# A change to a kernel

A Trainium2 kernel in Tile for eight cores. Each change is traced through the code before it is run; then its result is given, and at the end why.

## The inputs

From the reference program:

~~~python
kernel_name = 'mk_macaron_d1_jaxref_r8_86c20f'
~~~

The reference program's inputs, by name, type and shape, before any split over the cores:

~~~text
L0_attn_x: bfloat16 [4, 512, 512]
L0_attn_Wqkv: bfloat16 [512, 384]
L0_attn_bqkv: bfloat16 [384]
L0_attn_Wo: bfloat16 [128, 512]
L0_attn_bo: bfloat16 [512]
L0_ffn_router_w: bfloat16 [512, 16]
L0_ffn_router_b: bfloat16 [16]
L0_ffn_router_bias: bfloat16 [16]
L0_ffn_ew1: bfloat16 [16, 512, 128]
L0_ffn_eb1: bfloat16 [16, 128]
L0_ffn_ew2: bfloat16 [16, 512, 128]
L0_ffn_eb2: bfloat16 [16, 128]
L0_ffn_ew3: bfloat16 [16, 128, 512]
L0_ffn_eb3: bfloat16 [16, 512]
L0_ffn_sw1: bfloat16 [512, 256]
L0_ffn_sb1: bfloat16 [256]
L0_ffn_sw2: bfloat16 [512, 256]
L0_ffn_sb2: bfloat16 [256]
L0_ffn_sw3: bfloat16 [256, 512]
L0_ffn_sb3: bfloat16 [512]
~~~

## The kernel

This version passes the check below.

~~~python
import concourse.bass as bass
from concourse import mybir
from concourse.libnrt import ArmIdentity, get_dma_mask_from_physical, logical_to_physical_core_id
from concourse.masks import make_identity
BF = mybir.dt.bfloat16
F32 = mybir.dt.float32
U32 = mybir.dt.uint32
ALU = mybir.AluOpType
ACT = mybir.ActivationFunctionType
AX = mybir.AxisListType
ET = mybir.EngineType
E = 16
D = 512
NEXP = 16
def input_shard_spec():
    return {"L0_attn_x": (("core_a", "core_b"), "hbm", None)}
def kernel(tc, ins, outs):
    nc = tc.nc
    out = outs[0]
    g = {k[3:]: v for k, v in ins.items()}
    with (
        tc.sbuf_pool(name="const", bufs=1) as cp,
        tc.sbuf_pool(name="work", bufs=2) as wp,
        tc.sbuf_pool(name="big", bufs=1) as bp,
        tc.psum_pool(name="ps", bufs=2) as pp,
    ):
        x0 = bp.tile([128, 2, D], BF, name="x0")
        nc.sync.dma_start(out=x0[:], in_=g["attn_x"][0, :, :].rearrange("(p j) d -> p j d", j=2))
        rw = cp.tile([128, 4, E], BF, name="rw")
        nc.scalar.dma_start(out=rw[:], in_=g["ffn_router_w"][:, :].rearrange("(p k) e -> p k e", k=4))
        rows = cp.tile([1, 16 + 384], BF, name="rows")
        nc.scalar.dma_start(out=rows[:, 0:16], in_=g["ffn_router_b"][:].unsqueeze(0))
        nc.scalar.dma_start(out=rows[:, 16:400], in_=g["attn_bqkv"][:].unsqueeze(0))
        rbias = cp.tile([128, E], BF, name="rbias")
        nc.gpsimd.dma_start(out=rbias[:], in_=g["ffn_router_bias"][:].partition_broadcast(128))
        sw1 = cp.tile([128, 4, 256], BF, name="sw1")
        sw2 = cp.tile([128, 4, 256], BF, name="sw2")
        sw3 = cp.tile([128, 2, D], BF, name="sw3")
        nc.sync.dma_start(out=sw1[:], in_=g["ffn_sw1"][:, :].rearrange("(p k) i -> p k i", k=4))
        nc.sync.dma_start(out=sw2[:], in_=g["ffn_sw2"][:, :].rearrange("(p k) i -> p k i", k=4))
        nc.sync.dma_start(out=sw3[:], in_=g["ffn_sw3"][:, :].rearrange("(p k) i -> p k i", k=2))
        sb = cp.tile([128, 2, 2], BF, name="sb")
        nc.scalar.dma_start(out=sb[:, 0, :], in_=g["ffn_sb1"][:].rearrange("(p k) -> p k", k=2))
        nc.scalar.dma_start(out=sb[:, 1, :], in_=g["ffn_sb2"][:].rearrange("(p k) -> p k", k=2))
        eb12 = cp.tile([16, 2, 128], BF, name="eb12")
        nc.scalar.dma_start(out=eb12[:, 0, :], in_=g["ffn_eb1"][:, :])
        nc.scalar.dma_start(out=eb12[:, 1, :], in_=g["ffn_eb2"][:, :])
        b3 = cp.tile([17, D], BF, name="b3")
        nc.scalar.dma_start(out=b3[0:16, :], in_=g["ffn_eb3"][:, :])
        nc.scalar.dma_start(out=b3[16:17, :], in_=g["ffn_sb3"][:].unsqueeze(0))
        wqkv = cp.tile([128, 4, 384], BF, name="wqkv")
        nc.gpsimd.dma_start(out=wqkv[:], in_=g["attn_Wqkv"][:, :].rearrange("(p k) i -> p k i", k=4))
        wo = cp.tile([128, D], BF, name="wo")
        nc.gpsimd.dma_start(out=wo[:], in_=g["attn_Wo"][:, :])
        bo = cp.tile([128, D], BF, name="bo")
        nc.gpsimd.dma_start(out=bo[:], in_=g["attn_bo"][:].partition_broadcast(128))
        w1, w2, w3 = [], [], []
        NCH = 4
        for c in range(4):
            for nm, lst in (("ew1", w1), ("ew2", w2)):
                t = cp.tile([128, NCH, 4, 128], BF, name=f"{nm}_{c}")
                nc.sync.dma_start(out=t[:], in_=g["ffn_" + nm][c * NCH:(c + 1) * NCH, :, :].rearrange("e (p k) i -> p e k i", k=4))
                lst += [t[:, i] for i in range(NCH)]
            t = cp.tile([128, NCH, D], BF, name=f"ew3_{c}")
            nc.sync.dma_start(out=t[:], in_=g["ffn_ew3"][c * NCH:(c + 1) * NCH, :, :].rearrange("e p d -> p e d"))
            w3 += [t[:, i] for i in range(NCH)]
        ident = cp.tile([128, 128], BF, name="ident")
        make_identity(nc, ident[:])
        ones = cp.tile([128, 256], BF, name="ones")
        nc.vector.memset(ones[:], 1.0)
        mhalf = cp.tile([128, 2], F32, name="mhalf")
        nc.vector.memset(mhalf[:], -0.5)
        iota = cp.tile([128, E], F32, name="iota")
        nc.gpsimd.iota(iota[:], pattern=[[1, E]], base=0, channel_multiplier=0, allow_small_or_imprecise_dtypes=True)
        gT = cp.tile([17, 256], BF, name="gT")
        nc.vector.memset(gT[:], 1.0)
        bps = pp.tile([128, 2, E], F32, name="bps", tag="misc")
        for i in range(2):
            nc.tensor.matmul(bps[:, i, :], eb12[:, i, :], ident[0:16, 0:16], start=True, stop=True)
        b12 = cp.tile([128, 2, E], F32, name="b12")
        nc.vector.tensor_copy(b12[:], bps[:])
        qps = pp.tile([128, 2], F32, name="qps", tag="misc")
        for i in range(2):
            nc.tensor.matmul(qps[:, i:i + 1], rows[0:1, 16 + 128 * i:16 + 128 * (i + 1)], ones[0:1, 0:1], start=True, stop=True)
        qkb = cp.tile([128, 2], F32, name="qkb")
        scale = 128 ** -0.5
        nc.vector.tensor_scalar(qkb[:, 0:1], qps[:, 0:1], scale, None, ALU.mult)
        nc.vector.tensor_copy(qkb[:, 1:2], qps[:, 1:2])
        def layernorm_T(xt, nm):
            xT = wp.tile([128, 4, 256], BF, name="xT", tag="xT")
            mv = wp.tile([128, 2, 2], F32, name="mv", tag="mv")
            for j in range(2):
                st = wp.tile([128, 6], F32, name="st", tag="st")
                nc.vector.bn_stats(st[:], xt[:, j, :])
                nc.vector.bn_aggr(mv[:, j, :], st[:])
            ve = wp.tile([128, 2], F32, name="ve", tag="ve")
            nc.vector.tensor_scalar(ve[:], mv[:, :, 1], 1e-5, None, ALU.add)
            rstd = wp.tile([128, 2], F32, name="rstd", tag="rstd")
            nc.gpsimd.tensor_tensor(rstd[:], ve[:], mhalf[:], ALU.pow)
            for j in range(2):
                xn = wp.tile([128, D], BF, name="xn", tag="xn")
                nc.vector.tensor_scalar(xn[:], xt[:, j, :], mv[:, j, 0:1], rstd[:, j:j + 1], ALU.subtract, ALU.mult)
                tp = pp.tile([128, 4, 128], BF, name="tp", tag="misc")
                xv = xn[:].rearrange("t (p k) -> t k p", k=4)
                for k in range(4):
                    nc.tensor.transpose(tp[:, k, :], xv[:, k, :], ident[:])
                if j == 0:
                    nc.vector.tensor_copy(xT[:, :, j * 128:(j + 1) * 128], tp[:])
                else:
                    nc.scalar.copy(xT[:, :, j * 128:(j + 1) * 128], tp[:])
            return xT
        def ffn(xt, xT, xo):
            lp = pp.tile([128, 2, E], F32, name="lp", tag="misc")
            for j in range(2):
                for k in range(4):
                    nc.tensor.matmul(lp[:, j, :], xT[:, k, j * 128:(j + 1) * 128], rw[:, k, :], start=(k == 0), stop=False)
                nc.tensor.matmul(lp[:, j, :], ones[0:1, 0:128], rows[0:1, 0:16], start=False, stop=True)
            nmx = wp.tile([128, 2], F32, name="nmx", tag="nmx")
            nc.vector.tensor_reduce(nmx[:], lp[:], AX.X, ALU.max, negate=True)
            ex = wp.tile([128, 2, E], F32, name="ex", tag="ex")
            sm = wp.tile([128, 2], F32, name="sm", tag="sm")
            for j in range(2):
                nc.scalar.activation(ex[:, j, :], lp[:, j, :], ACT.Exp, bias=nmx[:, j:j + 1], accum_out=sm[:, j:j + 1])
            rs = wp.tile([128, 2], F32, name="rs", tag="rs")
            nc.vector.reciprocal(rs[:], sm[:])
            gate = wp.tile([128, 2, E], BF, name="gate", tag="gate")
            for j in range(2):
                sc = wp.tile([128, E], F32, name="sc", tag="sc")
                nc.vector.scalar_tensor_tensor(sc[:], ex[:, j, :], rs[:, j:j + 1], rbias[:], ALU.mult, ALU.add)
                m8 = wp.tile([128, 8], F32, name="m8", tag="m8")
                nc.vector.max(m8[:], sc[:])
                i8 = wp.tile([128, 8], U32, name="i8", tag="i8")
                nc.vector.max_index(i8[:], m8[:], sc[:])
                f2 = wp.tile([128, 2], F32, name="f2", tag="f2")
                nc.vector.tensor_copy(f2[:], i8[:, 0:2])
                eq = wp.tile([128, E], F32, name="eq", tag="eq")
                nc.vector.tensor_scalar(eq[:], iota[:], f2[:, 0:1], None, ALU.is_equal)
                mk = wp.tile([128, E], F32, name="mk", tag="mk")
                nc.vector.scalar_tensor_tensor(mk[:], iota[:], f2[:, 1:2], eq[:], ALU.is_equal, ALU.add)
                nc.vector.tensor_tensor(gate[:, j, :], mk[:], sc[:], ALU.mult)
            gp = pp.tile([16, 256], BF, name="gp", tag="misc")
            for j in range(2):
                nc.tensor.transpose(gp[:, j * 128:(j + 1) * 128], gate[:, j, :], ident[:])
            nc.vector.tensor_copy(gT[0:16, :], gp[:])
            yp = [pp.tile([128, D], F32, name=f"yp{j}", tag=f"yp{j}", bufs=1) for j in range(2)]
            units = [("s", i) for i in range(2)] + [("e", i) for i in range(NEXP)]
            for u, (kind, i) in enumerate(units):
                hp = pp.tile([128, 2, 256], F32, name="hp", tag="hp")
                for m in range(2):
                    for k in range(4):
                        if kind == "s":
                            w = (sw1, sw2)[m][:, k, :].rearrange("p (q s) -> p s q", s=2)[:, i, :]
                        else:
                            w = (w1, w2)[m][i][:, k, :]
                        nc.tensor.matmul(hp[:, m, :], w, xT[:, k, :], start=(k == 0), stop=(k == 3))
                bb = (sb[:, 0, i:i + 1], sb[:, 1, i:i + 1]) if kind == "s" else (b12[:, 0, i:i + 1], b12[:, 1, i:i + 1])
                s = wp.tile([128, 256], BF, name="s", tag="s")
                nc.scalar.activation(s[:], hp[:, 0, :], ACT.Silu, bias=bb[0])
                h = wp.tile([128, 256], BF, name="h", tag="h")
                nc.vector.scalar_tensor_tensor(h[:], hp[:, 1, :], bb[1], s[:], ALU.add, ALU.mult)
                if kind == "e":
                    gb = pp.tile([128, 256], F32, name="gb", tag="misc")
                    nc.tensor.matmul(gb[:], ident[0:16, i:i + 1].to_broadcast([16, 128]), gT[0:16, :], start=True, stop=True)
                    hg = wp.tile([128, 256], BF, name="hg", tag="hg")
                    nc.vector.tensor_tensor(hg[:], h[:], gb[:], ALU.mult)
                    h, w = hg, w3[i]
                else:
                    w = sw3[:, i, :]
                for j in range(2):
                    nc.tensor.matmul(yp[j][:], h[:, j * 128:(j + 1) * 128], w, start=(u == 0), stop=False)
            for j in range(2):
                nc.tensor.matmul(yp[j][:], gT[:, j * 128:(j + 1) * 128], b3[:], start=False, stop=True)
                nc.vector.scalar_tensor_tensor(xo[:, j, :], yp[j][:], 0.5, xt[:, j, :], ALU.mult, ALU.add)
        x1 = bp.tile([128, 2, D], F32, name="x1")
        ffn(x0, layernorm_T(x0, "a"), x1)
        xT = layernorm_T(x1, "b")
        x1b = bp.tile([128, 2, D], F32, name="x1b")
        for j in range(2):
            nc.gpsimd.tensor_tensor(x1b[:, j, :], x1[:, j, :], bo[:], ALU.add)
        qT = bp.tile([128, 256], BF, name="qT")
        kv = [bp.tile([128, 512], BF, name=f"kv{i}") for i in range(2)]
        hp = pp.tile([128, 2, 256], F32, name="hp", tag="hp")
        for m in range(2):
            for k in range(4):
                nc.tensor.matmul(hp[:, m, :], wqkv[:, k, m * 128:(m + 1) * 128], xT[:, k, :], start=(k == 0), stop=(k == 3))
        vp = pp.tile([128, 2, 128], F32, name="vp", tag="misc")
        for j in range(2):
            for k in range(4):
                nc.tensor.matmul(vp[:, j, :], xT[:, k, j * 128:(j + 1) * 128], wqkv[:, k, 256:384], start=(k == 0), stop=False)
            nc.tensor.matmul(vp[:, j, :], ones[0:1, 0:128], rows[0:1, 16 + 256:16 + 384], start=False, stop=True)
        nc.vector.tensor_scalar(kv[0][:, 0:256], hp[:, 1, :], qkb[:, 1:2], None, ALU.add)
        nc.scalar.activation(qT[:], hp[:, 0, :], ACT.Identity, bias=qkb[:, 0:1], scale=scale)
        nc.vector.tensor_copy(kv[0][:, 256:512], vp[:].rearrange("p j d -> p (j d)"))
        gath = bp.tile([128, 7, 2 * D], BF, name="gath")
        with tc.collective(replica_groups=[list(range(8))], shared_outs=[kv[1][:], gath[:]], sems=2) as cc:
            recv, recv2 = cc.sems
            for arm in tc.SwitchCoreId([ET.Pool], n=128):
                me = arm.logical % 8
                peer = logical_to_physical_core_id(arm.logical - me + (me ^ 1), 0)
                mask = get_dma_mask_from_physical(arm.pa.phys, peer)
                cc.remote_dma(kv[1][:], kv[0][:], remote_sem=recv, pid=peer % 8, routing_id=arm.pa.rid, dma_engine_mask=mask)
                cc.wait_inc(recv, bin(mask).count("1"), acquire=[kv[1][:]])
            pT = bp.tile([128, 4, 256], BF, name="pT")
            rsum = wp.tile([128, 2], F32, name="rsum", tag="rsum")
            for j in range(2):
                sp = pp.tile([128, 512], F32, name="sp", tag="hp")
                for h in range(2):
                    nc.tensor.matmul(sp[:, h * 256:(h + 1) * 256], qT[:, j * 128:(j + 1) * 128], kv[h][:, 0:256], start=True, stop=True)
                nm = wp.tile([128, 1], F32, name="nm", tag="nm")
                nc.vector.tensor_reduce(nm[:], sp[:], AX.X, ALU.max, negate=True)
                p = wp.tile([128, 512], BF, name="p", tag="p")
                nc.scalar.activation(p[:], sp[:], ACT.Exp, bias=nm[:], accum_out=rsum[:, j:j + 1])
                tp = pp.tile([128, 4, 128], BF, name="tp", tag="misc")
                for k in range(4):
                    nc.tensor.transpose(tp[:, k, :], p[:, k * 128:(k + 1) * 128], ident[:])
                nc.vector.tensor_copy(pT[:, :, j * 128:(j + 1) * 128], tp[:])
            rinv = wp.tile([128, 2], F32, name="rinv", tag="rinv")
            nc.vector.reciprocal(rinv[:], rsum[:])
            op = pp.tile([128, 256], F32, name="op", tag="misc")
            for k in range(4):
                nc.tensor.matmul(op[:], kv[k // 2][:, 256 + (k % 2) * 128:256 + (k % 2 + 1) * 128], pT[:, k, :], start=(k == 0), stop=(k == 3))
            oT = bp.tile([128, 256], BF, name="oT")
            nc.vector.tensor_copy(oT[:], op[:])
            x2 = bp.tile([128, 2, D], F32, name="x2")
            for j in range(2):
                ap = pp.tile([128, 512], F32, name="ap", tag="hp")
                nc.tensor.matmul(ap[:], oT[:, j * 128:(j + 1) * 128], wo[:], start=True, stop=True)
                nc.vector.scalar_tensor_tensor(x2[:, j, :], ap[:], rinv[:, j:j + 1], x1b[:, j, :], ALU.mult, ALU.add)
            res = bp.tile([128, 2, D], BF, name="res")
            ffn(x2, layernorm_T(x2, "c"), res)
            for arm in tc.SwitchCoreId([ET.Pool], n=128):
                me = arm.logical % 8
                base = arm.logical - me
                root = logical_to_physical_core_id(base, 0)
                if me:
                    mask = get_dma_mask_from_physical(arm.pa.phys, root)
                    cc.remote_dma(gath[:, me - 1, :], res[:].rearrange("p j d -> p (j d)"), remote_sem=recv2, pid=root % 8, routing_id=arm.pa.rid, dma_engine_mask=mask)
                else:
                    n = sum(bin(get_dma_mask_from_physical(logical_to_physical_core_id(base + r, 0), root)).count("1") for r in range(1, 8))
                    cc.wait_inc(recv2, n, acquire=[gath[:]])
        pid = nc.sync.partition_id()
        o = out[:, :, :].rearrange("b (h p j) d -> (b h) p (j d)", h=2, j=2)
        nc.sync.dma_start(out=o[0], in_=res[:].rearrange("p j d -> p (j d)"), cond=(pid == 0))
        nc.sync.dma_start(out=o[1:8].rearrange("r p f -> p r f"), in_=gath[:], cond=(pid == 0))
~~~

## The check

Each version is built for the chip and then run in the instruction-level simulator with its race detector on. The run must end, and the outputs must be finite and agree with the reference within bounds. A version can fail by a data race, a semaphore race, a deadlock, NaN or inf, wrong values, a read of memory that it has not written, or a refusal by the build. The simulator fills memory that was never written with NaN and refuses most reads of bytes that still belong to an earlier tile. Tile gives a tile its slot at its first write; tiles of one tag take their slots in the order in which the code first writes them, while other ready work may be reordered; a deadlock over slots is found when the kernel is built.

## Change 1, to the kernel above

~~~diff
--- before.py
+++ after.py
@@ -1,7 +1,8 @@
 import concourse.bass as bass
 from concourse import mybir
 from concourse.libnrt import ArmIdentity, get_dma_mask_from_physical, logical_to_physical_core_id
-from concourse.masks import make_identity
+import ml_dtypes
+import numpy as np
 BF = mybir.dt.bfloat16
 F32 = mybir.dt.float32
 U32 = mybir.dt.uint32
@@ -11,7 +12,7 @@
 ET = mybir.EngineType
 E = 16
 D = 512
-NEXP = 16
+NBASE = 2
 def input_shard_spec():
     return {"L0_attn_x": (("core_a", "core_b"), "hbm", None)}
 def kernel(tc, ins, outs):
@@ -24,128 +25,161 @@
         tc.sbuf_pool(name="big", bufs=1) as bp,
         tc.psum_pool(name="ps", bufs=2) as pp,
     ):
-        x0 = bp.tile([128, 2, D], BF, name="x0")
-        nc.sync.dma_start(out=x0[:], in_=g["attn_x"][0, :, :].rearrange("(p j) d -> p j d", j=2))
+        x0 = [bp.tile([128, D], BF, name=f"x0_{j}") for j in range(2)]
+        xv = g["attn_x"][0, :, :].rearrange("(p j) d -> j p d", j=2)
+        rbias = cp.tile([128, E], BF, name="rbias")
+        nc.gpsimd.dma_start(out=rbias[:], in_=g["ffn_router_bias"][:].partition_broadcast(128))
+        for j in range(2):
+            nc.sync.dma_start(out=x0[j][:], in_=xv[j])
+        cst = np.zeros((128, 145), dtype=np.float32)
+        cst[:, :128] = np.eye(128)
+        cst[:, 128:144] = np.arange(16)
+        cst[:, 144] = np.arange(128)
+        ident = cp.tile([128, 145], BF, name="ident")
+        nc.scalar.dma_start(out=ident[:], in_=nc.inline_tensor(cst.astype(ml_dtypes.bfloat16), name="cst")[:, :])
+        nc.scalar.preload_act_table_set("exp_and_others")
         rw = cp.tile([128, 4, E], BF, name="rw")
         nc.scalar.dma_start(out=rw[:], in_=g["ffn_router_w"][:, :].rearrange("(p k) e -> p k e", k=4))
         rows = cp.tile([1, 16 + 384], BF, name="rows")
-        nc.scalar.dma_start(out=rows[:, 0:16], in_=g["ffn_router_b"][:].unsqueeze(0))
-        nc.scalar.dma_start(out=rows[:, 16:400], in_=g["attn_bqkv"][:].unsqueeze(0))
-        rbias = cp.tile([128, E], BF, name="rbias")
-        nc.gpsimd.dma_start(out=rbias[:], in_=g["ffn_router_bias"][:].partition_broadcast(128))
+        nc.gpsimd.dma_start(out=rows[:, 0:16], in_=g["ffn_router_b"][:].unsqueeze(0))
         sw1 = cp.tile([128, 4, 256], BF, name="sw1")
         sw2 = cp.tile([128, 4, 256], BF, name="sw2")
         sw3 = cp.tile([128, 2, D], BF, name="sw3")
         nc.sync.dma_start(out=sw1[:], in_=g["ffn_sw1"][:, :].rearrange("(p k) i -> p k i", k=4))
         nc.sync.dma_start(out=sw2[:], in_=g["ffn_sw2"][:, :].rearrange("(p k) i -> p k i", k=4))
-        nc.sync.dma_start(out=sw3[:], in_=g["ffn_sw3"][:, :].rearrange("(p k) i -> p k i", k=2))
         sb = cp.tile([128, 2, 2], BF, name="sb")
-        nc.scalar.dma_start(out=sb[:, 0, :], in_=g["ffn_sb1"][:].rearrange("(p k) -> p k", k=2))
-        nc.scalar.dma_start(out=sb[:, 1, :], in_=g["ffn_sb2"][:].rearrange("(p k) -> p k", k=2))
+        nc.gpsimd.dma_start(out=sb[:, 0, :], in_=g["ffn_sb1"][:].rearrange("(p k) -> p k", k=2))
+        nc.gpsimd.dma_start(out=sb[:, 1, :], in_=g["ffn_sb2"][:].rearrange("(p k) -> p k", k=2))
         eb12 = cp.tile([16, 2, 128], BF, name="eb12")
-        nc.scalar.dma_start(out=eb12[:, 0, :], in_=g["ffn_eb1"][:, :])
-        nc.scalar.dma_start(out=eb12[:, 1, :], in_=g["ffn_eb2"][:, :])
+        nc.gpsimd.dma_start(out=eb12[:, 0, :], in_=g["ffn_eb1"][:, :])
+        nc.gpsimd.dma_start(out=eb12[:, 1, :], in_=g["ffn_eb2"][:, :])
+        nc.gpsimd.dma_start(out=sw3[:], in_=g["ffn_sw3"][:, :].rearrange("(p k) i -> p k i", k=2))
         b3 = cp.tile([17, D], BF, name="b3")
-        nc.scalar.dma_start(out=b3[0:16, :], in_=g["ffn_eb3"][:, :])
-        nc.scalar.dma_start(out=b3[16:17, :], in_=g["ffn_sb3"][:].unsqueeze(0))
+        nc.gpsimd.dma_start(out=b3[0:16, :], in_=g["ffn_eb3"][:, :])
+        nc.gpsimd.dma_start(out=b3[16:17, :], in_=g["ffn_sb3"][:].unsqueeze(0))
         wqkv = cp.tile([128, 4, 384], BF, name="wqkv")
         nc.gpsimd.dma_start(out=wqkv[:], in_=g["attn_Wqkv"][:, :].rearrange("(p k) i -> p k i", k=4))
+        nc.gpsimd.dma_start(out=rows[:, 16:400], in_=g["attn_bqkv"][:].unsqueeze(0))
         wo = cp.tile([128, D], BF, name="wo")
         nc.gpsimd.dma_start(out=wo[:], in_=g["attn_Wo"][:, :])
         bo = cp.tile([128, D], BF, name="bo")
         nc.gpsimd.dma_start(out=bo[:], in_=g["attn_bo"][:].partition_broadcast(128))
-        w1, w2, w3 = [], [], []
-        NCH = 4
-        for c in range(4):
-            for nm, lst in (("ew1", w1), ("ew2", w2)):
-                t = cp.tile([128, NCH, 4, 128], BF, name=f"{nm}_{c}")
-                nc.sync.dma_start(out=t[:], in_=g["ffn_" + nm][c * NCH:(c + 1) * NCH, :, :].rearrange("e (p k) i -> p e k i", k=4))
-                lst += [t[:, i] for i in range(NCH)]
-            t = cp.tile([128, NCH, D], BF, name=f"ew3_{c}")
-            nc.sync.dma_start(out=t[:], in_=g["ffn_ew3"][c * NCH:(c + 1) * NCH, :, :].rearrange("e p d -> p e d"))
-            w3 += [t[:, i] for i in range(NCH)]
-        ident = cp.tile([128, 128], BF, name="ident")
-        make_identity(nc, ident[:])
         ones = cp.tile([128, 256], BF, name="ones")
         nc.vector.memset(ones[:], 1.0)
-        mhalf = cp.tile([128, 2], F32, name="mhalf")
-        nc.vector.memset(mhalf[:], -0.5)
-        iota = cp.tile([128, E], F32, name="iota")
-        nc.gpsimd.iota(iota[:], pattern=[[1, E]], base=0, channel_multiplier=0, allow_small_or_imprecise_dtypes=True)
         gT = cp.tile([17, 256], BF, name="gT")
         nc.vector.memset(gT[:], 1.0)
-        bps = pp.tile([128, 2, E], F32, name="bps", tag="misc")
-        for i in range(2):
-            nc.tensor.matmul(bps[:, i, :], eb12[:, i, :], ident[0:16, 0:16], start=True, stop=True)
-        b12 = cp.tile([128, 2, E], F32, name="b12")
-        nc.vector.tensor_copy(b12[:], bps[:])
-        qps = pp.tile([128, 2], F32, name="qps", tag="misc")
-        for i in range(2):
-            nc.tensor.matmul(qps[:, i:i + 1], rows[0:1, 16 + 128 * i:16 + 128 * (i + 1)], ones[0:1, 0:1], start=True, stop=True)
-        qkb = cp.tile([128, 2], F32, name="qkb")
+        w1 = [cp.tile([128, 4, 128], BF, name=f"w1_{s}") for s in range(E)]
+        w2 = [cp.tile([128, 4, 128], BF, name=f"w2_{s}") for s in range(E)]
+        w3 = [cp.tile([128, D], BF, name=f"w3_{s}") for s in range(E)]
+        order = cp.tile([128, E], U32, name="order")
+        sl = cp.tile([128, E], F32, name="sl")
+        left = cp.tile([128, E], F32, name="left")
+        nc.vector.max(sl[:, 0:8], rbias[:])
+        nc.vector.max_index(order[:, 0:8], sl[:, 0:8], rbias[:])
+        nc.vector.match_replace(left[:], sl[:, 0:8], rbias[:], -3.0e38)
+        nc.vector.max(sl[:, 8:16], left[:])
+        nc.vector.max_index(order[:, 8:16], sl[:, 8:16], left[:])
+        for s0 in (0, 8):
+            reg = nc.values_load_multi_w_load_instructions(order[0:1, s0:s0 + 8], engines=[ET.SP], min_val=0, max_val=E - 1,
+                                                           skip_runtime_bounds_check_because="indices into a row of 16")[1]
+            for i in range(8):
+                e, s = reg[i], s0 + i
+                nc.sync.dma_start(out=w1[s][:], in_=g["ffn_ew1"][bass.ds(e, 1), :, :].rearrange("e (p k) i -> p (e k) i", k=4))
+                nc.sync.dma_start(out=w2[s][:], in_=g["ffn_ew2"][bass.ds(e, 1), :, :].rearrange("e (p k) i -> p (e k) i", k=4))
+                nc.sync.dma_start(out=w3[s][:], in_=g["ffn_ew3"][bass.ds(e, 1), :, :].rearrange("e p d -> p (e d)"))
+        def slot_tables():
+            oh = cp.tile([16, 17], BF, name="oh")
+            nc.vector.tensor_tensor(oh[:, 0:16], order[0:16, :], ident[0:16, 144:145].to_broadcast([16, 16]), ALU.is_equal)
+            with nc.allow_low_precision("sum of zeros and at most one one"):
+                nc.vector.tensor_reduce(oh[:, 16:17], oh[:, 8:16], AX.X, ALU.add)
+            ohh = cp.tile([16, 16], BF, name="ohh")
+            nc.vector.tensor_scalar(ohh[:], oh[:, 0:16], 0.5, None, ALU.mult)
+            bps = pp.tile([128, 2, 16], F32, name="bps", tag="misc", bufs=3)
+            for i in range(2):
+                nc.tensor.matmul(bps[:, i, :], eb12[:, i, :], oh[:, 0:16], start=True, stop=True)
+            b12 = cp.tile([128, 2, 16], F32, name="b12")
+            nc.vector.tensor_copy(b12[:], bps[:])
+            b1h = cp.tile([128, 16], F32, name="b1h")
+            nc.vector.tensor_scalar(b1h[:], bps[:, 0, :], 0.5, None, ALU.mult)
+            sbf = cp.tile([128, 4], F32, name="sbf")
+            nc.vector.tensor_scalar(sbf[:, 0:2], sb[:, 0, :], 0.5, None, ALU.mult)
+            nc.vector.tensor_copy(sbf[:, 2:4], sb[:, 1, :])
+            return oh, ohh, b12, b1h, sbf
         scale = 128 ** -0.5
-        nc.vector.tensor_scalar(qkb[:, 0:1], qps[:, 0:1], scale, None, ALU.mult)
-        nc.vector.tensor_copy(qkb[:, 1:2], qps[:, 1:2])
+        iota = ident[:, 128:144]
         def layernorm_T(xt, nm):
             xT = wp.tile([128, 4, 256], BF, name="xT", tag="xT")
             mv = wp.tile([128, 2, 2], F32, name="mv", tag="mv")
+            rstd = wp.tile([128, 2], F32, name="rstd", tag="rstd")
+            nmr = wp.tile([128, 1], F32, name="nmr", tag="nmr")
             for j in range(2):
                 st = wp.tile([128, 6], F32, name="st", tag="st")
-                nc.vector.bn_stats(st[:], xt[:, j, :])
+                nc.vector.bn_stats(st[:], xt[j][:])
                 nc.vector.bn_aggr(mv[:, j, :], st[:])
-            ve = wp.tile([128, 2], F32, name="ve", tag="ve")
-            nc.vector.tensor_scalar(ve[:], mv[:, :, 1], 1e-5, None, ALU.add)
-            rstd = wp.tile([128, 2], F32, name="rstd", tag="rstd")
-            nc.gpsimd.tensor_tensor(rstd[:], ve[:], mhalf[:], ALU.pow)
-            for j in range(2):
+                nc.gpsimd.tensor_scalar(rstd[:, j:j + 1], mv[:, j, 1:2], 1e-5, -0.5, ALU.add, ALU.pow)
                 xn = wp.tile([128, D], BF, name="xn", tag="xn")
-                nc.vector.tensor_scalar(xn[:], xt[:, j, :], mv[:, j, 0:1], rstd[:, j:j + 1], ALU.subtract, ALU.mult)
-                tp = pp.tile([128, 4, 128], BF, name="tp", tag="misc")
-                xv = xn[:].rearrange("t (p k) -> t k p", k=4)
+                if j == 0:
+                    nc.vector.scalar_tensor_tensor(nmr[:], mv[:, 0, 0:1], -1.0, rstd[:, 0:1], ALU.mult, ALU.mult)
+                    nc.scalar.activation(xn[:], xt[j][:], ACT.Identity, bias=nmr[:], scale=rstd[:, 0:1])
+                else:
+                    nc.vector.tensor_scalar(xn[:], xt[j][:], mv[:, j, 0:1], rstd[:, j:j + 1], ALU.subtract, ALU.mult)
+                tp = pp.tile([128, 4, 128], BF, name="tp", tag="misc", bufs=3)
+                xk = xn[:].rearrange("t (p k) -> t k p", k=4)
                 for k in range(4):
-                    nc.tensor.transpose(tp[:, k, :], xv[:, k, :], ident[:])
+                    nc.tensor.transpose(tp[:, k, :], xk[:, k, :], ident[:, 0:128])
                 if j == 0:
+                    nc.scalar.copy(xT[:, :, j * 128:(j + 1) * 128], tp[:])
+                else:
                     nc.vector.tensor_copy(xT[:, :, j * 128:(j + 1) * 128], tp[:])
-                else:
-                    nc.scalar.copy(xT[:, :, j * 128:(j + 1) * 128], tp[:])
             return xT
-        def ffn(xt, xT, xo):
-            lp = pp.tile([128, 2, E], F32, name="lp", tag="misc")
+        tables = []
+        def ffn(xt, xT, finish):
+            lp = [pp.tile([128, E], F32, name="lp", tag="misc", bufs=3) for j in range(2)]
+            sc = wp.tile([128, 2, E], F32, name="sc", tag="sc")
+            i8 = wp.tile([128, 2, 8], U32, name="i8", tag="i8")
             for j in range(2):
                 for k in range(4):
-                    nc.tensor.matmul(lp[:, j, :], xT[:, k, j * 128:(j + 1) * 128], rw[:, k, :], start=(k == 0), stop=False)
-                nc.tensor.matmul(lp[:, j, :], ones[0:1, 0:128], rows[0:1, 0:16], start=False, stop=True)
-            nmx = wp.tile([128, 2], F32, name="nmx", tag="nmx")
-            nc.vector.tensor_reduce(nmx[:], lp[:], AX.X, ALU.max, negate=True)
-            ex = wp.tile([128, 2, E], F32, name="ex", tag="ex")
-            sm = wp.tile([128, 2], F32, name="sm", tag="sm")
-            for j in range(2):
-                nc.scalar.activation(ex[:, j, :], lp[:, j, :], ACT.Exp, bias=nmx[:, j:j + 1], accum_out=sm[:, j:j + 1])
-            rs = wp.tile([128, 2], F32, name="rs", tag="rs")
-            nc.vector.reciprocal(rs[:], sm[:])
+                    nc.tensor.matmul(lp[j][:], xT[:, k, j * 128:(j + 1) * 128], rw[:, k, :], start=(k == 0), stop=False)
+                nc.tensor.matmul(lp[j][:], ones[0:1, 0:128], rows[0:1, 0:16], start=False, stop=True)
+                nmx = wp.tile([128, 1], F32, name="nmx", tag="nmx")
+                nc.vector.tensor_reduce(nmx[:], lp[j][:], AX.X, ALU.max, negate=True)
+                ex = wp.tile([128, E], F32, name="ex", tag="ex")
+                sm = wp.tile([128, 1], F32, name="sm", tag="sm")
+                nc.scalar.activation(ex[:], lp[j][:], ACT.Exp, bias=nmx[:], accum_out=sm[:])
+                rs = wp.tile([128, 1], F32, name="rs", tag="rs")
+                nc.vector.reciprocal(rs[:], sm[:])
+                nc.vector.scalar_tensor_tensor(sc[:, j, :], ex[:], rs[:], rbias[:], ALU.mult, ALU.add)
+                m8 = wp.tile([128, 8], F32, name="m8", tag="m8")
+                nc.vector.max(m8[:], sc[:, j, :])
+                nc.vector.max_index(i8[:, j, :], m8[:], sc[:, j, :])
+            eq = wp.tile([128, 2, 2, E], BF, name="eq", tag="eq")
+            for j in range(2):
+                nc.vector.tensor_tensor(eq[:, j, :, :], i8[:, j, 0:2].unsqueeze(2).to_broadcast([128, 2, E]),
+                                        iota.unsqueeze(1).to_broadcast([128, 2, E]), ALU.is_equal)
+            mk = wp.tile([128, 2, E], BF, name="mk", tag="mk")
+            nc.vector.tensor_tensor(mk[:], eq[:, :, 0, :], eq[:, :, 1, :], ALU.add)
             gate = wp.tile([128, 2, E], BF, name="gate", tag="gate")
-            for j in range(2):
-                sc = wp.tile([128, E], F32, name="sc", tag="sc")
-                nc.vector.scalar_tensor_tensor(sc[:], ex[:, j, :], rs[:, j:j + 1], rbias[:], ALU.mult, ALU.add)
-                m8 = wp.tile([128, 8], F32, name="m8", tag="m8")
-                nc.vector.max(m8[:], sc[:])
-                i8 = wp.tile([128, 8], U32, name="i8", tag="i8")
-                nc.vector.max_index(i8[:], m8[:], sc[:])
-                f2 = wp.tile([128, 2], F32, name="f2", tag="f2")
-                nc.vector.tensor_copy(f2[:], i8[:, 0:2])
-                eq = wp.tile([128, E], F32, name="eq", tag="eq")
-                nc.vector.tensor_scalar(eq[:], iota[:], f2[:, 0:1], None, ALU.is_equal)
-                mk = wp.tile([128, E], F32, name="mk", tag="mk")
-                nc.vector.scalar_tensor_tensor(mk[:], iota[:], f2[:, 1:2], eq[:], ALU.is_equal, ALU.add)
-                nc.vector.tensor_tensor(gate[:, j, :], mk[:], sc[:], ALU.mult)
-            gp = pp.tile([16, 256], BF, name="gp", tag="misc")
-            for j in range(2):
-                nc.tensor.transpose(gp[:, j * 128:(j + 1) * 128], gate[:, j, :], ident[:])
-            nc.vector.tensor_copy(gT[0:16, :], gp[:])
+            nc.vector.tensor_tensor(gate[:], mk[:], sc[:], ALU.mult)
+            if not tables:
+                tables.append(slot_tables())
+            oh, ohh, b12, b1h, sbf = tables[0]
+            gp = pp.tile([16, 256], BF, name="gp", tag="misc", bufs=3)
+            for j in range(2):
+                nc.tensor.transpose(gp[:, j * 128:(j + 1) * 128], gate[:, j, :], ident[:, 0:128])
+            nc.scalar.copy(gT[0:16, :], gp[:])
+            ce = pp.tile([16, 1], F32, name="ce", tag="misc", bufs=3)
+            for j in range(2):
+                nc.tensor.matmul(ce[:], mk[:, j, :], ones[:, 0:1], start=(j == 0), stop=(j == 1))
+            cb = wp.tile([16, 1], BF, name="cb", tag="cb")
+            nc.vector.tensor_copy(cb[:], ce[:])
+            cs = pp.tile([1, 17], F32, name="cs", tag="misc", bufs=3)
+            nc.tensor.matmul(cs[:], cb[:], oh[:], start=True, stop=True)
+            ctl = wp.tile([1, 17], U32, name="ctl", tag="ctl")
+            nc.vector.tensor_copy(ctl[:], cs[:])
             yp = [pp.tile([128, D], F32, name=f"yp{j}", tag=f"yp{j}", bufs=1) for j in range(2)]
-            units = [("s", i) for i in range(2)] + [("e", i) for i in range(NEXP)]
-            for u, (kind, i) in enumerate(units):
-                hp = pp.tile([128, 2, 256], F32, name="hp", tag="hp")
+            hs = {}
+            def hidden(kind, i):
+                hp = pp.tile([128, 2, 256], F32, name="hp", tag="hp", bufs=3)
                 for m in range(2):
                     for k in range(4):
                         if kind == "s":
@@ -153,37 +187,72 @@
                         else:
                             w = (w1, w2)[m][i][:, k, :]
                         nc.tensor.matmul(hp[:, m, :], w, xT[:, k, :], start=(k == 0), stop=(k == 3))
-                bb = (sb[:, 0, i:i + 1], sb[:, 1, i:i + 1]) if kind == "s" else (b12[:, 0, i:i + 1], b12[:, 1, i:i + 1])
-                s = wp.tile([128, 256], BF, name="s", tag="s")
-                nc.scalar.activation(s[:], hp[:, 0, :], ACT.Silu, bias=bb[0])
-                h = wp.tile([128, 256], BF, name="h", tag="h")
-                nc.vector.scalar_tensor_tensor(h[:], hp[:, 1, :], bb[1], s[:], ALU.add, ALU.mult)
-                if kind == "e":
-                    gb = pp.tile([128, 256], F32, name="gb", tag="misc")
-                    nc.tensor.matmul(gb[:], ident[0:16, i:i + 1].to_broadcast([16, 128]), gT[0:16, :], start=True, stop=True)
-                    hg = wp.tile([128, 256], BF, name="hg", tag="hg")
-                    nc.vector.tensor_tensor(hg[:], h[:], gb[:], ALU.mult)
-                    h, w = hg, w3[i]
+                h = wp.tile([128, 256], BF, name=f"h{kind}{i}", tag=f"h{kind}{i}", bufs=1)
+                th = wp.tile([128, 256], F32, name="th", tag="th", bufs=3)
+                t2 = wp.tile([128, 256], F32, name="t2", tag="t2")
+                if kind == "s":
+                    nc.scalar.activation(th[:], hp[:, 0, :], ACT.Tanh, bias=sbf[:, i:i + 1], scale=0.5)
+                    hb = wp.tile([128, 256], F32, name="hb", tag="hb")
+                    nc.scalar.activation(hb[:], hp[:, 0, :], ACT.Identity, bias=sbf[:, i:i + 1], scale=0.5)
+                    nc.vector.scalar_tensor_tensor(t2[:], th[:], 1.0, hb[:], ALU.add, ALU.mult)
+                    nc.vector.scalar_tensor_tensor(h[:], hp[:, 1, :], sbf[:, 2 + i:3 + i], t2[:], ALU.add, ALU.mult)
+                    hs[kind, i] = (h, sw3[:, i, :])
                 else:
-                    w = sw3[:, i, :]
-                for j in range(2):
-                    nc.tensor.matmul(yp[j][:], h[:, j * 128:(j + 1) * 128], w, start=(u == 0), stop=False)
-            for j in range(2):
+                    nc.scalar.activation(th[:], hp[:, 0, :], ACT.Tanh, bias=b1h[:, i:i + 1], scale=0.5)
+                    gb = pp.tile([128, 256], F32, name="gb", tag="misc", bufs=3)
+                    nc.tensor.matmul(gb[:], ohh[:, i:i + 1].to_broadcast([16, 128]), gT[0:16, :], start=True, stop=True)
+                    t1 = wp.tile([128, 256], F32, name="t1", tag="t1")
+                    nc.vector.scalar_tensor_tensor(t1[:], th[:], 1.0, gb[:], ALU.add, ALU.mult)
+                    nc.vector.scalar_tensor_tensor(t2[:], hp[:, 0, :], b12[:, 0, i:i + 1], t1[:], ALU.add, ALU.mult)
+                    nc.vector.scalar_tensor_tensor(h[:], hp[:, 1, :], b12[:, 1, i:i + 1], t2[:], ALU.add, ALU.mult)
+                    hs[kind, i] = (h, w3[i][:])
+            def project(kind, i, j, first=False):
+                h, w = hs[kind, i]
+                nc.tensor.matmul(yp[j][:], h[:, j * 128:(j + 1) * 128], w, start=first, stop=False)
+            hidden("s", 0)
+            hidden("s", 1)
+            for s_ in range(NBASE):
+                hidden("e", s_)
+            cond = nc.values_load_multi_w_load_instructions(ctl[0:1, NBASE:17], engines=[ET.PE, ET.Activation, ET.DVE], min_val=0, max_val=1024,
+                                                            skip_runtime_bounds_check_because="token counts")[1]
+            def slots(fn):
+                for s_ in range(NBASE, 8):
+                    with tc.If(cond[s_ - NBASE] > 0):
+                        fn(s_)
+                with tc.If(cond[16 - NBASE] > 0):
+                    for s_ in range(8, E):
+                        with tc.If(cond[s_ - NBASE] > 0):
+                            fn(s_)
+            slots(lambda s_: hidden("e", s_))
+            for j in range(2):
+                project("s", 0, j, True)
+                project("s", 1, j)
+                for s_ in range(NBASE):
+                    project("e", s_, j)
+                slots(lambda s_: project("e", s_, j))
                 nc.tensor.matmul(yp[j][:], gT[:, j * 128:(j + 1) * 128], b3[:], start=False, stop=True)
-                nc.vector.scalar_tensor_tensor(xo[:, j, :], yp[j][:], 0.5, xt[:, j, :], ALU.mult, ALU.add)
-        x1 = bp.tile([128, 2, D], F32, name="x1")
-        ffn(x0, layernorm_T(x0, "a"), x1)
+                finish(j, yp[j])
+        x1 = [bp.tile([128, D], F32, name=f"x1_{j}") for j in range(2)]
+        def finish1(j, yp):
+            nc.vector.scalar_tensor_tensor(x1[j][:], yp[:], 0.5, x0[j][:], ALU.mult, ALU.add)
+        ffn(x0, layernorm_T(x0, "a"), finish1)
+        qps = pp.tile([128, 2], F32, name="qps", tag="misc", bufs=3)
+        for i in range(2):
+            nc.tensor.matmul(qps[:, i:i + 1], rows[0:1, 16 + 128 * i:16 + 128 * (i + 1)], ones[0:1, 0:1], start=True, stop=True)
+        qkb = cp.tile([128, 2], F32, name="qkb")
+        nc.vector.tensor_scalar(qkb[:, 0:1], qps[:, 0:1], scale, None, ALU.mult)
+        nc.vector.tensor_copy(qkb[:, 1:2], qps[:, 1:2])
         xT = layernorm_T(x1, "b")
         x1b = bp.tile([128, 2, D], F32, name="x1b")
         for j in range(2):
-            nc.gpsimd.tensor_tensor(x1b[:, j, :], x1[:, j, :], bo[:], ALU.add)
+            nc.gpsimd.tensor_tensor(x1b[:, j, :], x1[j][:], bo[:], ALU.add)
         qT = bp.tile([128, 256], BF, name="qT")
         kv = [bp.tile([128, 512], BF, name=f"kv{i}") for i in range(2)]
-        hp = pp.tile([128, 2, 256], F32, name="hp", tag="hp")
-        for m in range(2):
+        hp = pp.tile([128, 2, 256], F32, name="hp", tag="hp", bufs=3)
+        for m in (1, 0):
             for k in range(4):
                 nc.tensor.matmul(hp[:, m, :], wqkv[:, k, m * 128:(m + 1) * 128], xT[:, k, :], start=(k == 0), stop=(k == 3))
-        vp = pp.tile([128, 2, 128], F32, name="vp", tag="misc")
+        vp = pp.tile([128, 2, 128], F32, name="vp", tag="misc", bufs=3)
         for j in range(2):
             for k in range(4):
                 nc.tensor.matmul(vp[:, j, :], xT[:, k, j * 128:(j + 1) * 128], wqkv[:, k, 256:384], start=(k == 0), stop=False)
@@ -191,9 +260,12 @@
         nc.vector.tensor_scalar(kv[0][:, 0:256], hp[:, 1, :], qkb[:, 1:2], None, ALU.add)
         nc.scalar.activation(qT[:], hp[:, 0, :], ACT.Identity, bias=qkb[:, 0:1], scale=scale)
         nc.vector.tensor_copy(kv[0][:, 256:512], vp[:].rearrange("p j d -> p (j d)"))
-        gath = bp.tile([128, 7, 2 * D], BF, name="gath")
-        with tc.collective(replica_groups=[list(range(8))], shared_outs=[kv[1][:], gath[:]], sems=2) as cc:
-            recv, recv2 = cc.sems
+        gath = [bp.tile([128, 7, D], BF, name=f"gath{j}") for j in range(2)]
+        res = [bp.tile([128, D], BF, name=f"res{j}") for j in range(2)]
+        pid = nc.sync.partition_id()
+        o = out[:, :, :].rearrange("b (h p j) d -> j (b h) p d", h=2, j=2)
+        with tc.collective(replica_groups=[list(range(8))], shared_outs=[kv[1][:], gath[0][:], gath[1][:]], sems=3) as cc:
+            recv = cc.sems[0]
             for arm in tc.SwitchCoreId([ET.Pool], n=128):
                 me = arm.logical % 8
                 peer = logical_to_physical_core_id(arm.logical - me + (me ^ 1), 0)
@@ -203,42 +275,41 @@
             pT = bp.tile([128, 4, 256], BF, name="pT")
             rsum = wp.tile([128, 2], F32, name="rsum", tag="rsum")
             for j in range(2):
-                sp = pp.tile([128, 512], F32, name="sp", tag="hp")
+                sp = pp.tile([128, 512], F32, name="sp", tag="hp", bufs=3)
                 for h in range(2):
                     nc.tensor.matmul(sp[:, h * 256:(h + 1) * 256], qT[:, j * 128:(j + 1) * 128], kv[h][:, 0:256], start=True, stop=True)
                 nm = wp.tile([128, 1], F32, name="nm", tag="nm")
                 nc.vector.tensor_reduce(nm[:], sp[:], AX.X, ALU.max, negate=True)
                 p = wp.tile([128, 512], BF, name="p", tag="p")
                 nc.scalar.activation(p[:], sp[:], ACT.Exp, bias=nm[:], accum_out=rsum[:, j:j + 1])
-                tp = pp.tile([128, 4, 128], BF, name="tp", tag="misc")
+                tp = pp.tile([128, 4, 128], BF, name="tp", tag="misc", bufs=3)
                 for k in range(4):
-                    nc.tensor.transpose(tp[:, k, :], p[:, k * 128:(k + 1) * 128], ident[:])
+                    nc.tensor.transpose(tp[:, k, :], p[:, k * 128:(k + 1) * 128], ident[:, 0:128])
                 nc.vector.tensor_copy(pT[:, :, j * 128:(j + 1) * 128], tp[:])
             rinv = wp.tile([128, 2], F32, name="rinv", tag="rinv")
             nc.vector.reciprocal(rinv[:], rsum[:])
-            op = pp.tile([128, 256], F32, name="op", tag="misc")
+            op = pp.tile([128, 256], F32, name="op", tag="misc", bufs=3)
             for k in range(4):
                 nc.tensor.matmul(op[:], kv[k // 2][:, 256 + (k % 2) * 128:256 + (k % 2 + 1) * 128], pT[:, k, :], start=(k == 0), stop=(k == 3))
             oT = bp.tile([128, 256], BF, name="oT")
             nc.vector.tensor_copy(oT[:], op[:])
-            x2 = bp.tile([128, 2, D], F32, name="x2")
-            for j in range(2):
-                ap = pp.tile([128, 512], F32, name="ap", tag="hp")
+            x2 = [bp.tile([128, D], F32, name=f"x2_{j}") for j in range(2)]
+            for j in range(2):
+                ap = pp.tile([128, 512], F32, name="ap", tag="hp", bufs=3)
                 nc.tensor.matmul(ap[:], oT[:, j * 128:(j + 1) * 128], wo[:], start=True, stop=True)
-                nc.vector.scalar_tensor_tensor(x2[:, j, :], ap[:], rinv[:, j:j + 1], x1b[:, j, :], ALU.mult, ALU.add)
-            res = bp.tile([128, 2, D], BF, name="res")
-            ffn(x2, layernorm_T(x2, "c"), res)
-            for arm in tc.SwitchCoreId([ET.Pool], n=128):
-                me = arm.logical % 8
-                base = arm.logical - me
-                root = logical_to_physical_core_id(base, 0)
-                if me:
-                    mask = get_dma_mask_from_physical(arm.pa.phys, root)
-                    cc.remote_dma(gath[:, me - 1, :], res[:].rearrange("p j d -> p (j d)"), remote_sem=recv2, pid=root % 8, routing_id=arm.pa.rid, dma_engine_mask=mask)
-                else:
-                    n = sum(bin(get_dma_mask_from_physical(logical_to_physical_core_id(base + r, 0), root)).count("1") for r in range(1, 8))
-                    cc.wait_inc(recv2, n, acquire=[gath[:]])
-        pid = nc.sync.partition_id()
-        o = out[:, :, :].rearrange("b (h p j) d -> (b h) p (j d)", h=2, j=2)
-        nc.sync.dma_start(out=o[0], in_=res[:].rearrange("p j d -> p (j d)"), cond=(pid == 0))
-        nc.sync.dma_start(out=o[1:8].rearrange("r p f -> p r f"), in_=gath[:], cond=(pid == 0))
+                nc.vector.scalar_tensor_tensor(x2[j][:], ap[:], rinv[:, j:j + 1], x1b[:, j, :], ALU.mult, ALU.add)
+            def finish2(j, yp):
+                nc.vector.scalar_tensor_tensor(res[j][:], yp[:], 0.5, x2[j][:], ALU.mult, ALU.add)
+                for arm in tc.SwitchCoreId([ET.Pool], n=128):
+                    me = arm.logical % 8
+                    base = arm.logical - me
+                    root = logical_to_physical_core_id(base, 0)
+                    if me:
+                        mask = get_dma_mask_from_physical(arm.pa.phys, root)
+                        cc.remote_dma(gath[j][:, me - 1, :], res[j][:], remote_sem=cc.sems[1 + j], pid=root % 8, routing_id=arm.pa.rid, dma_engine_mask=mask)
+                    else:
+                        n = sum(bin(get_dma_mask_from_physical(logical_to_physical_core_id(base + r, 0), root)).count("1") for r in range(1, 8))
+                        cc.wait_inc(cc.sems[1 + j], n, acquire=[gath[j][:]])
+                nc.sync.dma_start(out=o[j, 0], in_=res[j][:], cond=(pid == 0))
+                nc.sync.dma_start(out=o[j, 1:8].rearrange("r p f -> p r f"), in_=gath[j][:], cond=(pid == 0))
+            ffn(x2, layernorm_T(x2, "c"), finish2)
~~~

### Trace

1. The hunks, in order.
 - Imports and constants: `make_identity` goes, numpy and ml_dtypes come in, and `NBASE = 2` replaces `NEXP`.
 - Loads: `x0` becomes two [128, 512] tiles. `ident` becomes [128, 145] from an inline tensor. Small loads move to the gpsimd queue.
 - Experts: 48 tiles `w1/w2/w3[s]` are loaded through SP registers taken from `order`, which sorts `rbias`.
 - `slot_tables`: `oh`, `ohh`, `b12`, `b1h`, `sbf`.
 - `layernorm_T`: per-half `rstd` on gpsimd, with half 0 normalized on ScalarE.
 - Router: per-half `lp`, batched `eq`/`mk`/`gate`, then counts `ce`, `cs`, `ctl`.
 - `ffn`: `hidden` and `project`, with slots 2 to 15 under `tc.If`; Silu becomes Tanh.
 - PSUM tags: `misc` and `hp` go to `bufs=3`.
 - Tail: `gath` and `res` split by half, `sems=3`, and the gather moves into `finish2`.

2. PSUM space. `misc` 3 + `hp` 3 + `yp0` 1 + `yp1` 1 = 8 banks. The Trainium skill's PSUM page gives 8 banks of 2 KiB per partition. Every tile fits a bank: `hp` is 2×256×4 = 2048 bytes, `yp` is 2048, `tp` is 1024. Every `pp.tile` under `misc` or `hp` says `bufs=3`, including `sp`, `ap`, `vp`, `op` and `qps`. The sum is exactly full and fits.

3. SBUF. The expert weights are 16×3×1024 = 48 KiB per partition, as before. The 18 `h` tags add 18×512 bytes = 9 KiB, `gath` keeps 14 KiB, and the F32 temporaries add a few KiB. The total is far below the usable space.

4. Does `order` hold a permutation? `max` on `rbias` gives the eight largest values in `sl[:, 0:8]`, and `max_index` gives their positions. `match_replace` writes -3.0e38 over them in `left`; the second `max` and `max_index` fill columns 8 to 15 from the eight that remain. All 16 columns are written before `values_load...` reads `order[0:1, s0:s0 + 8]`. Equal BF16 biases would need `max_index` to give distinct positions, on which the Trainium skill does not say; the printed lines show no inputs that force it. The in/values pair mixes F32 maxima with BF16 data. BF16 widens to F32 exactly, so the compare is exact. A builder restriction on the mixed pair cannot be read from these lines and stays a small doubt.

5. Are the right weights in each slot? For s0 = 0, i = 0, `w1[0]` takes row `order[0]`; for s0 = 8, i = 7, `w1[15]` takes `order[15]`. The source `e (p k) i -> p (e k) i` has e of size 1, so it is [128, 4, 128], equal to the tile. `w3` becomes [128, 512]. The index stays in 0..15.

6. Slot tables. `oh[e, s]` compares `order[e, s]` with `ident[e, 144] = e`. `rbias` is broadcast to all partitions, so rows 0 to 15 of `order` are equal, and `oh` is the one-hot matrix. BF16 holds 0 to 127 exactly. `bps[:, i, :] = eb12[:, i, :].T @ oh` is the bias in slot order. The second `start=True` in that bank clears bits, not data, and each group is one matmul, so the first half survives. `oh[:, 16:17]` sums columns 8 to 15, at most one 1 per row, under the low-precision allowance. Both inputs start at partition 0. This closes.

7. Does Tanh reproduce Silu? For slots: `th = tanh(0.5*a + 0.5*b)`. `gb = ohh[:, i]` broadcast times `gT` = 0.5·gate of expert `order[i]`. `t1 = (th + 1)*gb` = gate·sigmoid; `t2 = (a + b)*t1`; `h = (hp1 + b2)*t2`. For shared units: `hb = 0.5a + 0.5b`, `(th + 1)*hb` = Silu. Each VectorE instruction has at most one PSUM tensor: `t1` takes `gb`, `t2` takes `hp[:, 0]`, `h` takes `hp[:, 1]`. That keeps the rule of one PSUM tensor input on the PSUM page. `b3` and `gT` both stay in expert order, so the final bias matmul agrees.

8. The counts. `ce[e]` sums `mk` over 128 rows for j = 0 and 1, so it is at most 256, which BF16 holds exactly along with every smaller integer. `cs[s]` is the count of expert `order[s]`, and `cs[16]` is the sum over slots 8 to 15, at most 512, within `max_val=1024`. `ctl[0:1, 2:17]` gives 15 registers: `cond[0]` is slot 2, `cond[13]` slot 15, `cond[14]` the sum. `cond[s_ - NBASE]` and `cond[16 - NBASE]` match. A skipped slot has zero gate on every token, so it would contribute nothing.

9. Can `project` read an `h` that was never written? Slot 2: `hidden("e", 2)` and both `project("e", 2, j)` test the same `cond[0]`; slot 15 tests `cond[14]` then `cond[13]` each time. Registers are not rewritten between. A taken read thus has a taken write. `h` tags have `bufs=1`; the second `ffn` writes its new tile after the first `ffn`'s projections. The bodies use only PE, ScalarE and VectorE, the three engines named in the register load. How Tile balances semaphores in an untaken branch is not printed.

10. Accumulation across the Ifs. `project("s", 0, j, True)` opens the group unconditionally. Later matmuls have `start=False`, and the final `b3` matmul is also unconditional. `yp[0]` and `yp[1]` are in separate banks, so neither start clears the other.

11. Slot deadlock in `misc`. First-write order in the first `ffn`: `tp`, `tp`, `lp0`, `lp1`, `bps`, `gp`, `ce`, `cs`, `gb`. With three slots, `gp` waits for `lp0`'s or an older tile's readers, `nmx` and `Exp`, which depend on no later `misc` tile. `cs` needs `ce` through `cb`. No cycle appears. In `hp`, each tile is freed by its own `h`, which needs only one `gb`.

12. LayerNorm. `tensor_scalar(... 1e-5, -0.5, ALU.add, ALU.pow)` on gpsimd touches SBUF only. Half 0: `nmr = -mean*rstd`, then `rstd*x + nmr` equals the VectorE form. `ident[:, 0:128]` is the identity. The name `xv` for the DRAM view is not shadowed, since the inner view is `xk`.

13. Tables. `preload_act_table_set("exp_and_others")` names a set that holds exp and tanh; Identity and copy are cheap filler functions. This closes.

14. The gather. Core 3 sends `res[j]` into `gath[j][:, 2, :]` and raises `cc.sems[1 + j]`; the root waits for the summed engine count on the same semaphore and acquires `gath[j]`. Could half 1's increments satisfy half 0's wait? No: semaphores 1 and 2 differ, and `recv` is 0. Both `gath` tiles are in `shared_outs`. The root's Pool wait for half 0 blocks no work of half 1, because Pool has no compute there; other cores do not wait on the root for half 0.

15. Output. Token index is h·256 + 2p + j; `o[j, 1:8]` as `p r f` is [128, 7, 512], equal to `gath[j]`. `o[j, 0]` takes `res[j]`. The two halves write disjoint DRAM rows.

16. Weighing. No traced step gives a fault. The riskiest new access is `project` on an `h` written under an If, closed by the identical `cond[s_ - NBASE]` in both calls of `slots`. Remaining doubt lies in mixed-dtype `max_index`, ties and branch handling. The forecast is a pass.

Verdict before the run: it passes the check (chance of passing: 73 in 100).

### Result

The version was refused by the build.

~~~text
AssertionError: tensor_scalar on nc.gpsimd: op0=add and op1=pow must each be one of bypass, add, subtract, mult, max, min, is_equal, is_gt, is_ge, is_le, is_lt, the Pool engine's TENSOR_SCALAR op set (neuron-cc: NCC_IXCG966 "Instruction engine check failed (Pool)"; a bit-vector op pair is a Vector-engine-only form there, NCC_IBIR766). not_equal and the bit-vector ops run on nc.vector.tensor_scalar; divide, pow, mod and abs_max on neither engine's tensor_scalar
~~~

## Trying a fix

The message names a tensor_scalar on nc.gpsimd with op0=add and op1=pow, and says that each op must belong to the Pool engine's TENSOR_SCALAR set, which lacks pow. The line is in layernorm_T: nc.gpsimd.tensor_scalar(rstd[:, j:j + 1], mv[:, j, 1:2], 1e-5, -0.5, ALU.add, ALU.pow). The change set it off by folding two instructions into one: a VectorE add of 1e-5 into ve, then nc.gpsimd.tensor_tensor with ALU.pow against mhalf, whose -0.5 memset it removed. Step 12 checked the memory that Pool touches, not the op. A repair has to supply (variance + 1e-5) to the power -0.5 through accepted forms. Moving the whole instruction to VectorE would not do, since the message denies pow to either engine's tensor_scalar. The tensor_tensor form built before the change, so it returns per half, keeping the new split. No other printed line issues a gpsimd tensor_scalar.

~~~diff
--- before.py
+++ after.py
@@ -67,4 +67,6 @@
         ones = cp.tile([128, 256], BF, name="ones")
         nc.vector.memset(ones[:], 1.0)
+        mhalf = cp.tile([128, 1], F32, name="mhalf")
+        nc.vector.memset(mhalf[:], -0.5)
         gT = cp.tile([17, 256], BF, name="gT")
         nc.vector.memset(gT[:], 1.0)
@@ -117,5 +119,7 @@
                 nc.vector.bn_stats(st[:], xt[j][:])
                 nc.vector.bn_aggr(mv[:, j, :], st[:])
-                nc.gpsimd.tensor_scalar(rstd[:, j:j + 1], mv[:, j, 1:2], 1e-5, -0.5, ALU.add, ALU.pow)
+                ve = wp.tile([128, 1], F32, name="ve", tag="ve")
+                nc.vector.tensor_scalar(ve[:], mv[:, j, 1:2], 1e-5, None, ALU.add)
+                nc.gpsimd.tensor_tensor(rstd[:, j:j + 1], ve[:], mhalf[:], ALU.pow)
                 xn = wp.tile([128, D], BF, name="xn", tag="xn")
                 if j == 0:
~~~

The add now runs on VectorE and the power uses the tensor_tensor form that the passing kernel already had, with all three Pool operands F32 of shape [128, 1]. SBUF grows by a few bytes per partition, PSUM not at all, and ve has two slots for two halves. The refusal came early in the build, so it may hide others: the mixed-dtype max_index and match_replace, tiles written under tc.If, or the split gather. A pass is somewhat likelier than not. Chance of passing: 68 in 100.

The patched version passed the check.

The run confirms that the build accepts the add on VectorE and the power in `tensor_tensor`, and that the outputs agree; the patched version was not run on a chip. The patch cures the fault and gives up only the fused instruction. The forecast lists "the mixed-dtype max_index and match_replace" as possibly hidden, but those calls on `rbias` precede the first `layernorm_T` call, so the assertion hid at most later build checks of them.

## Why change 1 failed

The rule is that the build checks each ALU op against the engine and the instruction form together. It comes from the message; before the change the lines were protected because the power went through gpsimd's `tensor_tensor`, with -0.5 read from a tile, and `tensor_scalar` did only the add.

On a chip. The build refuses this version, so no program exists and nothing reaches a chip.

The trace in hindsight. Step 12 went wrong. It quoted `tensor_scalar(... 1e-5, -0.5, ALU.add, ALU.pow)` and said of its legality only "on gpsimd touches SBUF only"; whether that form takes `ALU.pow` was assumed. The diff gave the warning: the only power that the passing code showed was in a `tensor_tensor` with a constant tile, so the fused form was a new pairing of engine, instruction and op with nothing printed to support it. The printed code marks the doubt; the list of allowed ops is in the message alone.

Step 16 then ranked `project` under the Ifs as the riskiest access and left this instruction out of the remaining doubts. The patched version passed with those accesses unchanged.

Step 14 also misdescribed the root: there is no "Pool wait for half 0", because `cc.wait_inc` by default executes nothing and holds no engine. The root's later accesses to `gath[j]`, here the output DMA that reads it, wait for the count. Its conclusions, that no wait on Pool for half 0 blocks work of half 1 and that the separate semaphores keep the halves apart, stand.

To carry over. When a change puts an ALU op into another instruction form or on another engine, as fusing two instructions can, check that op against what the engine accepts for that form: on gpsimd `pow` worked here in `tensor_tensor` and was refused in `tensor_scalar`.
